# A change to a kernel

A Trainium2 kernel in raw Bass. Each change is traced through the code before it is run; then its result is given, and at the end why.

## The inputs

From the reference program:

~~~python
kernel_name = 'mk_sandwich_d2_jaxref_r8_1597f1'
~~~

The reference program's inputs, by name, type and shape:

~~~text
L0_attn_hidden_states: float32 [1, 2048, 256]
L0_attn_w_qa: float32 [192, 256]
L0_attn_q_a_ln_w: float32 [192]
L0_attn_w_qb: float32 [3072, 192]
L0_attn_w_kva: float32 [128, 256]
L0_attn_kv_a_ln_w: float32 [64]
L0_attn_w_kvb: float32 [4096, 64]
L0_attn_w_o: float32 [256, 2048]
L0_ffn_gate_weight: float32 [8, 256]
L0_ffn_gate_w: float32 [8, 176, 256]
L0_ffn_up_w: float32 [8, 176, 256]
L0_ffn_down_w: float32 [8, 256, 176]
L0_ffn_sh_gate_w: float32 [352, 256]
L0_ffn_sh_up_w: float32 [352, 256]
L0_ffn_sh_down_w: float32 [256, 352]
L1_attn_W_in: float32 [256, 256]
L1_attn_b_in: float32 [256]
L1_attn_W_gate: float32 [256, 256]
L1_attn_b_gate: float32 [256]
L1_attn_forget_lambda: float32 [256]
L1_ffn_wq_gate: int32 [704, 256]
L1_ffn_s_gate: float32 [704]
L1_ffn_wq_up: int32 [704, 256]
L1_ffn_s_up: float32 [704]
L1_ffn_wq_down: int32 [256, 704]
L1_ffn_s_down: float32 [256]
~~~

## The kernel

This version passes the check below. Parts that the changes do not touch are left out, as marked.

~~~python
from contextlib import ExitStack
import numpy as np
import concourse.bass as bass
from concourse import mybir
F32 = mybir.dt.float32
F32R = mybir.dt.float32r
BF16 = mybir.dt.bfloat16
F16 = mybir.dt.float16
I32 = mybir.dt.int32
ALU = mybir.AluOpType
ACT = mybir.ActivationFunctionType
AX = mybir.AxisListType
P = 128
T = 2048
D = 256
KD = D // P
NT = T // P
BT = 512
NB = T // BT
TPB = BT // P
H, QL, KVL, DN, DR, DV = 16, 192, 64, 128, 64, 128
DQ = KVL + DR
QD = QL + QL - P
LAT = QD + KVL + DR
# ... lines 25 to 28 left out
HG = 4
# ... lines 30 to 40 left out
class Chain:
    def __init__(self, eng, sem):
        self.eng, self.sem, self.n = eng, sem, 0
    def inc(self, ins):
        self.n += 1
        ins.then_inc(self.sem, 1)
    def wait(self):
        self.eng.wait_ge(self.sem, self.n)
def f(ap):
    return ap.bitcast(F32)
def build(nc, x, w_lat, w_qn, w_qpe, w_kn, w_v, w_o, q_ln, kv_ln, cos2, sin2, gw, wg, wu, wd, sel,
          l_in, l_gate, l_b, l_lam, qg, qu, qd, sg, su, sd, out):
    with ExitStack() as whole:
        sems = {}
        def sem(name):
            if name not in sems:
                sems[name] = whole.enter_context(nc.semaphore(name))
            return sems[name]
# ... lines 59 to 64 left out
        def sbr(ctx, name, shape, dt=F32):
            return sb(ctx, name, shape, dt, "right")
# ... lines 67 to 71 left out
        for name in ("deviation", "x_added", "w_lo", "w_hi", "w_lat_in", "rope_in", "absorbed_in", "x_turned",
                     "lat_projected", "xT_out", "squared", "lat_turned", "lat_out", "wvo_made", "wvo_hi", "pool_step",
                     "constants", "measured", "rms", "ln_folded", "dve_step", "normed", "lat_normed", "k_lo", "wvo_lo",
                     "wq_made", "wq_hi", "projected", "q_turned", "scored", "p_turned", "valued", "q_copied", "q_hi", "exped",
                     "p_hi", "roped", "q_lo", "maximum", "p_lo", "o_out", "o_lo", "o_turned", "y_read", "y_summed",
# ... lines 77 to 84 left out
        X = sb(whole, "X", [P, NT, D])
# ... lines 86 to 95 left out
        def pool_rsqrt(pool, ch, dst, src, eps, scale=1.0):
            ch.inc(pool.tensor_scalar(dst, src, scale, eps, ALU.mult, ALU.add))
            ch.wait()
            return pool.tensor_tensor(dst, dst, mhalf[:, 0:dst.shape[1]], ALU.pow)
        def measure(dve, ch, t, y):
            ch.inc(dve.bn_stats(stats[:, t, :], y))
            ch.wait()
            dve.bn_aggr(mv[:, t, :], stats[:, t, :]).then_inc(sem("measured"), 1)
        def add_normed(dve, ch, t, y, tmp):
            dve.wait_ge(sem("deviation"), t + 1)
            ch.inc(dve.scalar_tensor_tensor(out=nmr[:, t:t + 1], in0=mv[:, t, 0:1], scalar=-1.0, in1=rs[:, t:t + 1],
                                            op0=ALU.mult, op1=ALU.mult))
            ch.wait()
            dve.tensor_scalar(tmp, y, rs[:, t:t + 1], nmr[:, t:t + 1], ALU.mult, ALU.add).then_inc(sem("y_read"), 1)
            dve.wait_ge(sem("y_read"), t + 1)
            dve.tensor_tensor(X[:, t, :], X[:, t, :], tmp, ALU.add).then_inc(sem("x_added"), 1)
        def slot_of(raw, piece, n):
            shape = piece[0].shape
            if len(shape) == 2:
                return raw[:, n % SLOTS, 0:shape[1]]
            return raw[:, n % SLOTS, 0:shape[1] * shape[2]].rearrange("p (k n) -> p k n", k=shape[1])
        def load_pieces(sp, raw, pieces):
            for n, piece in enumerate(pieces):
                if n >= SLOTS:
                    sp.wait_ge(sem("w_lo"), n - SLOTS + 1)
                sp.dma_start(slot_of(raw, piece, n), piece[0]).then_inc(sem(f"w_in{n % SLOTS}"), 16)
        def piece_hi(act, raw, pieces, n):
            act.wait_ge(sem(f"w_in{n % SLOTS}"), 16 * (n // SLOTS + 1))
            act.activation(pieces[n][1], slot_of(raw, pieces[n], n), ACT.Copy).then_inc(sem("w_hi"), 1)
        def piece_lo(dve, raw, pieces, n):
            dve.wait_ge(sem("w_hi"), n + 1)
            dve.tensor_tensor(pieces[n][2], slot_of(raw, pieces[n], n), f(pieces[n][1]), ALU.subtract).then_inc(sem("w_lo"), 1)
        weights = whole.enter_context(ExitStack())
        with ExitStack() as att:
# ... lines 130 to 137 stand in the diff
            cs = sbr(heads_in, "cs", [P, NT, DR // 2])
            sn = sbr(heads_in, "sn", [P, NT, DR // 2])
            with ExitStack() as pre:
                wl = sbr(pre, "wl", [P, KD, LAT])
                wqn = sbr(pre, "wqn", [P, H, QD])
                wqp0 = sbr(pre, "wqp0", [P, H, DR])
                wqp1 = sbr(pre, "wqp1", [P, H, DR])
                wk = sbr(pre, "wk", [P, H, KVL])
                wv = sbr(pre, "wv", [P, H, KVL])
                wo = sbr(pre, "wo", [P, H, D])
                qln0 = sbr(pre, "qln0", [P, 1])
                qln1 = sbr(pre, "qln1", [P, 1])
                kln = sbr(pre, "kln", [P, KVL])
                ck = sbr(pre, "ck", [P, NT, DR])
                sk = sbr(pre, "sk", [P, NT, DR])
                xn = sbr(pre, "xn", [P, 3, D])
                xnT = sbr(pre, "xnT", [P, 3, KD, P])
                kpe = sbr(pre, "kpe", [P, 3, 2, DR])
                latn = sbr(pre, "latn", [P, 3, LAT])
                junk = sbr(pre, "junk", [P, 2, QL])
                ss = sbr(pre, "ss", [P, NT, 2])
                rr = sbr(pre, "rr", [P, NT, 2])
                rt = sbr(pre, "rt", [P, 3, DR])
                pt = [ps(pre, f"pt{b}", [P, 512]) for b in range(2)]
                pl = [ps(pre, f"pl{b}", [P, 512]) for b in range(3)]
                pk = [ps(pre, f"pk{b}", [P, 512]) for b in range(3)]
                with nc.Block() as block:
                    @block.sync
                    def _(sp):
                        for g in range(4):
                            sp.dma_start(X[:, 4 * g:4 * g + 4, :], x[:, 4 * g:4 * g + 4, :]).then_inc(sem(f"dma_x{g}"), 16)
# ... lines 169 to 176 left out
                    def _(act):
# ... lines 178 to 189 left out
                        for t in range(NT + 3):
# ... lines 191 to 195 left out
                            if 1 <= t < NT + 1:
                                u = t - 1
                                act.wait_ge(sem("lat_projected"), u + 1)
                                if u:
                                    act.wait_ge(sem("squared"), 2 * u)
                                act.activation(junk[:, 0], pl[u % 3][:, 0:QL], ACT.Square, accum_out=ss[:, u, 0:1]).then_inc(sem("squared"), 1)
                                act.activation(junk[:, 1, 0:KVL], pl[u % 3][:, QD:QD + KVL], ACT.Square,
                                               accum_out=ss[:, u, 1:2]).then_inc(sem("squared"), 1)
                            if t >= 3:
                                u = t - 3
                                act.wait_ge(sem("lat_turned"), u + 1)
                                act.activation(lT_hi[:, :, u * P:(u + 1) * P], pk[u % 3][:, 0:3 * P].rearrange("p (k n) -> p k n", k=3),
                                               ACT.Copy).then_inc(sem("lat_out"), 1)
                        for j in range(H // 2):
                            act.wait_ge(sem("wvo_made"), j + 1)
                            act.activation(Wvo_hi[0:64, j], pk[j % 3][0:64, 0:D], ACT.Copy).then_inc(sem("wvo_hi"), 1)
                            act.activation(Wvo_hi[64:128, j], pk[j % 3][64:128, D:2 * D], ACT.Copy).then_inc(sem("wvo_hi"), 1)
                        act.wait_ge(sem("absorbed_in"), 16 * 12)
                        heads_of = lambda w: w.rearrange("p (h d) -> p h d", d=DQ)
                        act.activation(heads_of(W0_hi[:])[:, :, KVL:DQ], wqp0[:], ACT.Identity, scale=qln0[:]).then_inc(sem("wq_hi"), 1)
                        act.activation(heads_of(W1[:])[:, :, KVL:DQ], wqp1[:], ACT.Identity, scale=qln1[:]).then_inc(sem("wq_hi"), 1)
                        for g in range(2):
                            act.wait_ge(sem("wq_made"), g + 1)
                            h8 = slice(8 * g, 8 * g + 8)
                            act.activation(heads_of(W0_hi[:])[:, h8, 0:KVL], pt[g][:].rearrange("p (h d) -> p h d", h=8), ACT.Identity,
                                           scale=qln0[:]).then_inc(sem("wq_hi"), 1)
                            act.activation(heads_of(W1[:])[:, h8, 0:KVL], pl[g][:].rearrange("p (h d) -> p h d", h=8), ACT.Identity,
                                           scale=qln1[:]).then_inc(sem("wq_hi"), 1)
                    @block.gpsimd
                    def _(pool):
                        ch = Chain(pool, sem("pool_step"))
                        pool.memset(mhalf[:], -0.5)
# ... lines 228 to 236 stand in the diff
                        ch.inc(pool.affine_select(out=identb[:], in_=identb[:], compare_op=ALU.not_equal, fill=1.0, base=0,
                                                  pattern=[[-1, P]], channel_multiplier=1))
                        ch.inc(pool.affine_select(out=maskb[:], in_=maskb[:], compare_op=ALU.is_ge, fill=MASKED, base=0,
                                                  pattern=[[-1, P]], channel_multiplier=1))
                        ch.wait()
                        pool.memset(rt[:], 0.0).then_inc(sem("constants"), 1)
                        def deviation(t):
                            pool.wait_ge(sem("measured"), t + 1)
                            pool_rsqrt(pool, ch, rs[:, t:t + 1], mv[:, t, 1:2], LN_EPS).then_inc(sem("deviation"), 1)
                        deviation(0)
                        deviation(1)
                        for t in range(NT):
                            if t + 2 < NT:
                                deviation(t + 2)
                            pool.wait_ge(sem("squared"), 2 * t + 2)
                            ch.inc(pool.tensor_scalar(rr[:, t, 0:1], ss[:, t, 0:1], 1.0 / QL, RMS_EPS, ALU.mult, ALU.add))
                            ch.inc(pool.tensor_scalar(rr[:, t, 1:2], ss[:, t, 1:2], 1.0 / KVL, RMS_EPS, ALU.mult, ALU.add))
                            ch.wait()
                            pool.tensor_tensor(rr[:, t, :], rr[:, t, :], mhalf[:, 0:2], ALU.pow).then_inc(sem("rms"), 1)
                            if t in (9, 11):
                                w = wv if t == 9 else wk
                                pool.wait_ge(sem("absorbed_in"), 16 * 12)
                                pool.tensor_tensor(w[:], w[:], kln[:].unsqueeze(1).to_broadcast([P, H, KVL]), ALU.mult).then_inc(sem("ln_folded"), 1)
                    @block.vector
                    def _(dve):
                        ch = Chain(dve, sem("dve_step"))
                        def variance(t):
                            if t % 4 == 0:
                                dve.wait_ge(sem(f"dma_x{t // 4}"), 16)
                            ch.inc(dve.bn_stats(stats[:, t, :], X[:, t, :]))
                            ch.wait()
                            dve.bn_aggr(mv[:, t, :], stats[:, t, :]).then_inc(sem("measured"), 1)
                        def normed(t):
# ... lines 270 to 272 left out
                            dve.tensor_scalar(xn[:, t % 3, :], X[:, t, :], mv[:, t, 0:1], rs[:, t:t + 1],
                                              ALU.subtract, ALU.mult).then_inc(sem("normed"), 1)
                        def rope(t):
# ... lines 276 to 281 left out
                            ch.inc(dve.tensor_copy(kp[:, 0], pl[t % 3][:, QD + KVL:LAT]))
                            ch.wait()
                            dve.tensor_tensor(r[:, 0:32], kp[:, 0, 32:64], sk[:, t, 0:32], ALU.mult).then_inc(sem("dve_step"), 1)
                            dve.tensor_tensor(r[:, 32:64], kp[:, 0, 0:32], sk[:, t, 32:64], ALU.mult).then_inc(sem("dve_step"), 1)
                            dve.tensor_tensor(kp[:, 1], kp[:, 0], ck[:, t, :], ALU.mult).then_inc(sem("dve_step"), 1)
                            ch.n += 3
                        def latents(t):
# ... lines 289 to 291 left out
                            ch.wait()
                            L, N = pl[t % 3], latn[:, t % 3]
                            ch.inc(dve.tensor_scalar(N[:, QD:QD + KVL], L[:, QD:QD + KVL], rr[:, t, 1:2], None, ALU.mult))
                            dve.tensor_tensor(N[:, QD + KVL:LAT], kpe[:, t % 3, 1], rt[:, t % 3], ALU.add)
                            dve.tensor_scalar(N[:, 0:QD], L[:, 0:QD], rr[:, t, 0:1], None, ALU.mult).then_inc(sem("lat_normed"), 1)
                            ch.wait()
                            ch.inc(dve.tensor_copy(c_hi[:, t, 0:KVL], N[:, QD:QD + KVL]))
                            ch.wait()
                            ch.inc(dve.tensor_tensor(c_lo[:, t, 0:KVL], N[:, QD:QD + KVL], c_hi[:, t, 0:KVL], ALU.subtract))
# ... lines 301 to 327 left out
                        w_lows(wqp0[:], wqp1[:], slice(0, H), slice(KVL, DQ))
                        for g in range(2):
                            dve.wait_ge(sem("wq_hi"), 2 * g + 4)
                            w_lows(pt[g][:].rearrange("p (h d) -> p h d", h=8), pl[g][:].rearrange("p (h d) -> p h d", h=8),
                                   slice(8 * g, 8 * g + 8), slice(0, KVL))
# ... lines 333 to 360 left out
                                transposed(t)
                            if t == 1:
                                pe.wait_ge(sem("w_lat_in"), 48)
                            if 1 <= t < NT + 1:
                                latents(t - 1)
                            if t >= 3:
                                turned(t - 3)
                        pe.wait_ge(sem("ln_folded"), 2)
                        pe.wait_ge(sem("k_lo"), NT)
                        for j in range(H // 2):
                            if j >= 3:
                                pe.wait_ge(sem("wvo_lo"), j - 2)
                            pair = wv[:, 2 * j:2 * j + 2, :]
                            pe.matmul(pk[j % 3][:, 0:D], pair, wo[:, 2 * j, :], start=True, stop=True)
                            pe.matmul(pk[j % 3][:, D:2 * D], pair, wo[:, 2 * j + 1, :], start=True, stop=True).then_inc(sem("wvo_made"), 1)
                        for g in range(2):
                            for j in range(8):
                                h = 8 * g + j
                                pe.matmul(pt[g][:, j * 64:(j + 1) * 64], wqn[:, h, 0:P], wk[:, h, :], start=True, stop=True)
                                m = pe.matmul(pl[g][:, j * 64:(j + 1) * 64], wqn[:, h, P:QD], wk[:, h, :], start=True, stop=True)
                            m.then_inc(sem("wq_made"), 1)
                phase_end()
            OR = 4
            O = sb(att, "O", [P, OR, H * KVL])
            with ExitStack() as loop:
                qs = sbr(loop, "qs", [P, 2, HG, DQ])
                qt = sbr(loop, "qt", [P, HG, DR])
                qT_hi = sbr(loop, "qT_hi", [P, 2, HG * P], F32R)
                qT_lo = sbr(loop, "qT_lo", [P, 2, HG * P], F32R)
                pr = sbr(loop, "pr", [P, RING, BT])
                pT_hi = sbr(loop, "pT_hi", [P, 4, BT], F16)
# ... lines 392 to 398 stand in the diff
                tmp = sbr(loop, "tmp", [P, 2, D])
                xn = sbr(loop, "xn", [P, 2, D])
                pS = [ps(loop, f"pS{b}", [P, BT]) for b in range(4)]
                pT = [ps(loop, f"pT{b}", [P, BT]) for b in range(2)]
                pO = ps(loop, "pO", [P, BT])
                pQ = ps(loop, "pQ", [P, BT])
                tiles_in_order = [t for k in range(NT // 2) for t in (NT - 1 - k, k)]
                NG = NT * H // HG
                groups = [(pair * 2 + side, g) for pair in range(NT // 2) for g in range(H // HG) for side in range(2)]
                NP = HG * NG
                tile_at = lambda p: tiles_in_order[groups[p // HG][0]]
                chunk = [(p, c, min(4, tile_at(p) + 1 - 4 * c)) for p in range(NP) for c in range(tile_at(p) // 4 + 1)]
                first = [next(n for n, k in enumerate(chunk) if k[0] == p) for p in range(NP)] + [len(chunk)]
                n_chunks = first[NP]
                LAG = 2
                plan = [("project", 0), ("turn", 0), ("project", 1)] + [("scores", k) for k in range(first[1])]
                later = []
                sums_due = []
                def pass_steps():
                    for entry in list(later):
                        entry[0] -= 1
                        if entry[0] <= 0:
                            plan.append(entry[1])
                            later.remove(entry)
                def one_behind():
                    at = state["behind"]
                    plan.append(("probs", at))
                    if at >= LAG:
                        values_planned(at - LAG)
                    state["behind"] += 1
                    pass_steps()
                def values_planned(at):
                    plan.append(("values", at))
                    p = chunk[at][0]
                    if at + 1 != first[p + 1] or p % HG != HG - 1:
                        return
                    u, g = groups[p // HG]
# ... lines 436 to 446 left out
                for p in range(1, NP):
                    n = first[p + 1] - first[p]
                    placed = False
                    for k in range(n):
                        if k == 0 and p % HG == 2 and sums_due and ("o_turn", (sums_due[0], 1)) in plan:
# ... lines 452 to 454 left out
                        if k == 0 and p % HG == 1 and p // HG + 1 < NG:
                            plan.append(("turn", p // HG + 1))
                        for _ in range(min(n, 2) if last else int(k < n - 2)):
                            one_behind()
                            if last and not placed:
                                placed = True
                                if p % HG == 3 and p // HG + 2 < NG:
                                    plan.append(("project", p // HG + 2))
# ... lines 463 to 476 left out
                with nc.Block() as block:
                    @block.tensor
                    def _(pe):
# ... lines 480 to 491 left out
                        def project(i):
                            bank_q_free(("project", i))
                            u, g = groups[i]
                            t = tiles_in_order[u]
                            sl = slice(t * P, (t + 1) * P)
                            ws = slice(g * HG * DQ, (g + 1) * HG * DQ)
# ... lines 498 to 501 left out
                        def turn(i):
                            bank_q_free(("turn", i))
                            pe.wait_ge(sem("roped"), i + 1)
                            for h in range(HG):
                                m = pe.transpose(pQ[:, h * P:(h + 1) * P], qs[:, i % 2, h], ident[:])
                            m.then_inc(sem("q_turned"), 1)
                        def scores(at):
                            p, c, n = chunk[at]
                            i, h = divmod(p, HG)
# ... lines 511 to 513 left out
                            if at >= 4:
                                pe.wait_ge(sem("exped"), at - 3)
# ... lines 516 to 520 left out
                            if c == tile_at(p) // 4:
                                pe.matmul(pS[at % 4][:, (n - 1) * P:n * P], identb[:], maskb[:], start=False, stop=False,
                                          skip_group_check=True)
# ... lines 524 to 530 left out
                        def probs(at):
                            pe.wait_ge(sem("exped"), at + 1)
                            o = bank_t(("probs", at))
                            for k in range(chunk[at][2]):
                                m = pe.transpose(o[:, k * P:(k + 1) * P], pr[:, at % RING, k * P:(k + 1) * P], ident[:])
                            m.then_inc(sem("t_turned"), 1)
                        def o_turn(a):
                            u, k = a
                            pe.wait_ge(sem("o_out"), groups.index((u, 2 * k + 1)) + 1)
                            o = bank_t(("o_turn", a))
                            for j in range(4):
                                m = pe.transpose(o[:, j * P:(j + 1) * P], O[:, u % OR, (4 * k + j) * P:(4 * k + j + 1) * P], ident[:])
                            m.then_inc(sem("t_turned"), 1)
                        def x_turn(u):
                            pe.wait_ge(sem("xn_made"), u + 1)
                            o = bank_t(("x_turn", u))
                            for k in range(KD):
                                m = pe.transpose(o[:, k * P:(k + 1) * P], xn[:, u % 2, k * P:(k + 1) * P], ident[:])
                            m.then_inc(sem("t_turned"), 1)
                        def sum_(u):
                            bank_q_free(("sum", u))
                            done = t_index["o_turn", (u, 1)] + 1
                            pe.wait_ge(sem("t_hi"), done)
                            pe.wait_ge(sem("t_lo"), done)
                            n = 0
                            for j in range(H // 2):
                                for a, w in ((OT_hi, Wvo_hi), (OT_hi, Wvo_lo), (OT_lo, Wvo_hi)):
                                    m = pe.matmul(pQ[:, 0:D], a[:, u % 2, j], w[:, j], start=(n == 0), stop=(n == 23))
                                    n += 1
                            m.then_inc(sem("y_summed"), 1)
                        def values(at):
                            p, c, n = chunk[at]
                            done = t_index["probs", at] + 1
                            pe.wait_ge(sem("t_hi"), done)
# ... lines 565 to 578 stand in the diff
                        for step, at in plan:
                            if step in steps:
                                steps[step](at)
                    @block.scalar
                    def _(act):
                        def q_out(i):
                            act.wait_ge(sem("projected"), i + 1)
                            if i >= 2:
                                act.wait_ge(sem("q_turned"), i - 1)
                            act.activation(qs[:, i % 2], pQ[:].rearrange("p (h d) -> p h d", h=HG), ACT.Copy, scale=SCALE).then_inc(sem("q_copied"), 1)
                        def q_hi(i):
                            act.wait_ge(sem("q_turned"), i + 1)
                            act.activation(qT_hi[:, i % 2], pQ[:], ACT.Copy).then_inc(sem("q_hi"), 1)
                        def exp(at):
                            p, c, n = chunk[at]
                            if c == 0:
                                act.wait_ge(sem("maximum"), p + 1)
# ... lines 596 to 602 stand in the diff
                            act.wait_ge(sem("t_turned"), n + 1)
                            src = pT[n % 2][:, 0:widths[what](a)]
                            if what == "probs":
                                if a >= 4:
                                    act.wait_ge(sem("valued"), a - 3)
                                act.activation(pT_hi[:, a % 4, 0:chunk[a][2] * P], src, ACT.Copy).then_inc(sem("t_hi"), 1)
                            elif what == "o_turn":
                                u, k = a
                                if u >= 2:
                                    act.wait_ge(sem("y_summed"), u - 1)
                                act.activation(OT_hi[:, u % 2, 4 * k:4 * k + 4], src.rearrange("p (j n) -> p j n", j=4),
                                               ACT.Copy).then_inc(sem("t_hi"), 1)
                            else:
                                sl = slice(tiles_in_order[a] * P, (tiles_in_order[a] + 1) * P)
                                act.activation(lT_hi[:, 0:KD, sl], src.rearrange("p (k n) -> p k n", k=KD), ACT.Copy).then_inc(sem("t_hi"), 1)
                        def y_out(u):
                            act.wait_ge(sem("y_summed"), u + 1)
                            if u >= 2:
                                act.wait_ge(sem("y_read"), u - 1)
                            act.activation(yb[:, u % 2], pQ[:, 0:D], ACT.Copy).then_inc(sem("y_copied"), 1)
                        def x_norm(u):
                            t = tiles_in_order[u]
                            act.wait_ge(sem("x_deviation"), u + 1)
                            if u >= 2:
                                act.wait_ge(sem("t_turned"), t_index["x_turn", u - 2] + 1)
                            act.activation(xn[:, u % 2, :], X[:, t, :], ACT.Identity, bias=nmr[:, t:t + 1],
                                           scale=rs[:, t:t + 1]).then_inc(sem("xn_made"), 1)
                        exped = 0
                        scored = first[1]
                        waiting = None
                        for step, at in plan:
                            if step == "scores":
                                while exped <= at - 4:
                                    exp(exped)
                                    exped += 1
# ... lines 638 to 641 left out
                            elif step in ("probs", "o_turn", "x_turn"):
                                while step == "probs" and exped <= at:
                                    exp(exped)
                                    exped += 1
                                t_hi((step, at))
                                if step == "probs" and exped < min(scored, n_chunks):
                                    exp(exped)
                                    exped += 1
# ... lines 650 to 654 left out
                            elif step == "sum":
                                if exped < n_chunks:
# ... lines 657 to 662 left out
                    def _(pool):
                        ch = Chain(pool, sem("pool_step"))
                        def rope(i):
                            pool.wait_ge(sem("q_copied"), i + 1)
                            q, t = qs[:, i % 2, :, KVL:DQ], tiles_in_order[groups[i][0]]
                            over = lambda table: table[:, t, :].unsqueeze(1).to_broadcast([P, HG, DR // 2])
                            ch.inc(pool.tensor_tensor(qt[:, :, 0:32], q[:, :, 32:64], over(sn), ALU.mult))
                            ch.inc(pool.tensor_tensor(qt[:, :, 32:64], q[:, :, 0:32], over(sn), ALU.mult))
                            ch.wait()
                            ch.inc(pool.tensor_tensor(q[:, :, 0:32], q[:, :, 0:32], over(cs), ALU.mult))
                            ch.inc(pool.tensor_tensor(q[:, :, 32:64], q[:, :, 32:64], over(cs), ALU.mult))
                            ch.wait()
                            pool.tensor_tensor(q[:, :, 0:32], q[:, :, 0:32], qt[:, :, 0:32], ALU.subtract)
                            pool.tensor_tensor(q[:, :, 32:64], q[:, :, 32:64], qt[:, :, 32:64], ALU.add).then_inc(sem("roped"), 1)
                        def deviation(u, stats_sem, out_sem):
                            t = tiles_in_order[u]
                            pool.wait_ge(sem(stats_sem), u + 1)
                            ch.inc(pool_rsqrt(pool, ch, rs[:, t:t + 1], mv[:, t, 1:2], LN_EPS))
                            ch.wait()
# ... lines 682 to 690 left out
                    def _(dve):
                        ch = Chain(dve, sem("dve_step"))
# ... lines 693 to 695 left out
                        def maximum(at):
                            p, c, n = chunk[at]
                            n_c = tile_at(p) // 4 + 1
                            if c == 0 and p >= 4:
                                dve.wait_ge(sem("exped"), first[p - 3])
                            dve.wait_ge(sem("scored"), at + 1)
                            whole_ = nmx[:, p % 4:p % 4 + 1]
                            if n_c == 1:
                                dve.tensor_reduce(whole_, pS[at % 4][:, 0:n * P], AX.X, ALU.max, negate=True).then_inc(sem("maximum"), 1)
                                return
                            ch.inc(dve.tensor_reduce(cmx[:, p % 2, c:c + 1], pS[at % 4][:, 0:n * P], AX.X, ALU.max))
                            if c == n_c - 1:
                                ch.wait()
                                dve.tensor_reduce(whole_, cmx[:, p % 2, 0:n_c], AX.X, ALU.max, negate=True).then_inc(sem("maximum"), 1)
                        def t_lo(step):
                            what, a = step
                            n = t_index[step]
                            dve.wait_ge(sem("t_hi"), n + 1)
                            src = pT[n % 2][:, 0:widths[what](a)]
                            if what == "probs":
                                w = chunk[a][2] * P
                                dve.tensor_tensor(pT_lo[:, a % 4, 0:w], src, pT_hi[:, a % 4, 0:w], ALU.subtract).then_inc(sem("t_lo"), 1)
                            elif what == "o_turn":
                                u, k = a
                                ks = slice(4 * k, 4 * k + 4)
                                dve.tensor_tensor(OT_lo[:, u % 2, ks], src.rearrange("p (j n) -> p j n", j=4), f(OT_hi[:, u % 2, ks]),
                                                  ALU.subtract).then_inc(sem("t_lo"), 1)
                            else:
                                sl = slice(tiles_in_order[a] * P, (tiles_in_order[a] + 1) * P)
                                dve.tensor_tensor(lT_lo[:, 0:KD, sl], src.rearrange("p (k n) -> p k n", k=KD), f(lT_hi[:, 0:KD, sl]),
                                                  ALU.subtract).then_inc(sem("t_lo"), 1)
# ... lines 727 to 738 stand in the diff
                            ch.inc(dve.bn_stats(stats[:, t, :], yb[:, u % 2]))
                            ch.wait()
                            dve.bn_aggr(mv[:, t, :], stats[:, t, :]).then_inc(sem("y_stats"), 1)
                        def y_add(u):
                            t = tiles_in_order[u]
                            dve.wait_ge(sem("y_deviation"), u + 1)
                            dve.tensor_scalar(tmp[:, u % 2], yb[:, u % 2], rs[:, t:t + 1], nmr[:, t:t + 1], ALU.mult,
                                              ALU.add).then_inc(sem("y_read"), 1)
                            dve.wait_ge(sem("y_read"), u + 1)
                            dve.tensor_tensor(X[:, t, :], X[:, t, :], tmp[:, u % 2], ALU.add).then_inc(sem("x_added"), 1)
                        def x_measure(u):
                            t = tiles_in_order[u]
                            dve.wait_ge(sem("x_added"), u + 1)
                            ch.inc(dve.bn_stats(stats[:, t, :], X[:, t, :]))
                            ch.wait()
                            dve.bn_aggr(mv[:, t, :], stats[:, t, :]).then_inc(sem("x_stats"), 1)
                        own_steps = {"y_measure": y_measure, "y_add": y_add, "x_measure": x_measure}
                        turned = None
                        for step, at in plan:
                            if step != "values" and turned is not None:
                                t_lo(turned)
                                turned = None
                            if step == "scores":
                                maximum(at)
                            elif step == "turn":
                                q_lo(at)
                            elif step in ("probs", "o_turn", "x_turn"):
                                turned = (step, at)
                            elif step == "values" and at + 1 in first and chunk[at][0] % HG == HG - 1:
                                o_out(chunk[at][0] // HG)
# ... lines 769 to 776 left out
            heads_in.close()
# ... lines 778 to 783 left out
        def turned_norm(xT_hi, xT_lo):
            with ExitStack() as c:
# ... lines 786 to 788 left out
                with nc.Block() as block:
                    @block.vector
                    def _(dve):
                        ch = Chain(dve, sem("dve_step"))
                        for t in range(NT):
                            ch.inc(dve.bn_stats(stats[:, t, :], X[:, t, :]))
                            if t:
                                dve.bn_aggr(mv[:, t - 1, :], stats[:, t - 1, :]).then_inc(sem("measured"), 1)
                            ch.wait()
# ... lines 798 to 802 left out
                    def _(pool):
                        ch = Chain(pool, sem("pool_step"))
                        for g in range(NT // 2):
                            ts = slice(2 * g, 2 * g + 2)
                            pool.wait_ge(sem("measured"), 2 * g + 2)
                            ch.inc(pool_rsqrt(pool, ch, rs[:, ts], mv[:, ts, 1], LN_EPS))
                            ch.wait()
                            ch.inc(pool.tensor_tensor(nmr[:, ts], mv[:, ts, 0], rs[:, ts], ALU.mult))
                            ch.wait()
# ... lines 812 to 820 left out
                    def _(act):
                        def normed(t):
# ... lines 823 to 825 left out
                            act.activation(xn[:, t % 4, :], X[:, t, :], ACT.Identity, bias=nmr[:, t:t + 1],
# ... lines 827 to 836 left out
        def gated_ffn(xT, wg_, wu_, wd_, n_m, rows, n_routed=0, selb=None, wT=None, g_scale=None, u_scale=None, store=False,
                      pieces=(), due=lambda n: ()):
            with ExitStack() as c:
# ... lines 840 to 855 left out
                with nc.Block() as block:
                    @block.tensor
                    def _(pe):
# ... lines 859 to 878 left out
                        def down(n):
# ... lines 880 to 885 left out
                            for q in range(TPB):
                                qs_ = slice(q * P, (q + 1) * P)
                                for j, (a, w) in enumerate(((h_hi, wd_[0]), (h_hi, wd_[1]), (h_lo, wd_[0]))):
                                    mm = pe.matmul(pY[q // 2][:, q % 2, :], a[0:r, n % 3, qs_], w[0:r, m, :],
                                                   start=(m == 0 and q % 2 == 0 and j == 0), stop=(m == n_m - 1 and j == 2),
                                                   skip_group_check=True)
# ... lines 892 to 939 left out
                    def _(dve):
                        ch = Chain(dve, sem("dve_step"))
# ... lines 942 to 980 left out
                    def _(sp):
                        load_pieces(sp, raw, pieces)
                        if store:
                            for tb in range(NB):
                                sp.wait_ge(sem("x_added"), TPB * (tb + 1))
                                sp.dma_start(out[:, tb * TPB:(tb + 1) * TPB, :], X[:, tb * TPB:(tb + 1) * TPB, :]).then_inc(sem("dma_out"), 16)
# ... lines 987 to 993 left out
        with ExitStack() as moe:
# ... lines 995 to 999 left out
            with ExitStack() as c:
# ... lines 1001 to 1004 left out
                S = sb(c, "S", [P, NT, NE])
# ... lines 1006 to 1015 left out
                with nc.Block() as block:
# ... lines 1017 to 1069 left out
                    def _(dve):
                        ch = Chain(dve, sem("dve_step"))
                        def step(ins):
                            ch.inc(ins)
                            ch.wait()
                        def wide(ap, n):
                            return ap.unsqueeze(3).to_broadcast([P, NT, n, n])
                        def ranks(dst, src, n):
                            mine, other = wide(src, n), src.unsqueeze(2).to_broadcast([P, NT, n, n])
                            a, b = cmp1[:, :, 0:n, 0:n], cmp2[:, :, 0:n, 0:n]
                            ch.inc(dve.tensor_tensor(a, other, mine, ALU.is_gt))
                            step(dve.tensor_tensor(b, other, mine, ALU.is_equal))
                            step(dve.tensor_tensor(b, b, tri[:, 0:n, 0:n].unsqueeze(1).to_broadcast([P, NT, n, n]), ALU.mult))
                            step(dve.tensor_tensor(a, a, b, ALU.add))
                            step(dve.tensor_reduce(dst, a, AX.X, ALU.add))
                        def over(ap, n=NE):
                            return ap.unsqueeze(2).to_broadcast([P, NT, n])
# ... lines 1087 to 1092 left out
                        step(dve.tensor_reduce(small[:, 0, :], L[:], AX.X, ALU.max))
                        dve.tensor_tensor(S[:], L[:], over(small[:, 0, :]), ALU.subtract).then_inc(sem("logits_less"), 1)
                        dve.wait_ge(sem("router_exp"), 1)
                        step(dve.tensor_reduce(small[:, 1, :], S[:], AX.X, ALU.add))
                        step(dve.reciprocal(small[:, 2, :], small[:, 1, :]))
                        step(dve.tensor_tensor(S[:], S[:], over(small[:, 2, :]), ALU.mult))
                        step(dve.tensor_reduce(G[:, 0], S[:].rearrange("p t (g e) -> p t g e", e=2), AX.X, ALU.max))
# ... lines 1100 to 1102 left out
                        step(dve.tensor_tensor(M[:].rearrange("p t (g e) -> p t g e", e=2), S[:].rearrange("p t (g e) -> p t g e", e=2),
                                               G[:, 1].unsqueeze(3).to_broadcast([P, NT, 4, 2]), ALU.mult))
# ... lines 1105 to 1126 left out
        with ExitStack() as lru:
            with ExitStack() as c:
# ... lines 1129 to 1141 left out
                with nc.Block() as block:
# ... lines 1143 to 1174 left out
                    def _(act):
# ... lines 1176 to 1178 left out
                        for n, (tb, e, w) in enumerate(gates):
                            act.wait_ge(sem("gate_summed"), n + 1)
                            dst = (si, al)[w][:, e, tb * BT:(tb + 1) * BT]
                            act.activation(dst, pg[n % 4][:], ACT.Sigmoid, bias=lb[:, w, e:e + 1]).then_inc(sem("gated"), 1)
# ... lines 1183 to 1190 left out
                        for e in range(KD):
                            act.wait_ge(sem("one_less"), e + 1)
                            act.activation(be[:, e, :], be[:, e, :], ACT.Sqrt, bias=eps[:]).then_inc(sem("beta"), 1)
                        for t in range(NT):
# ... lines 1195 to 1197 left out
                            act.activation(tmp[:, t % 4], py[t % 4][:, 0:D], ACT.Identity, bias=nmr[:, t:t + 1],
                                           scale=rs[:, t:t + 1]).then_inc(sem("y_normed"), 1)
                    @block.gpsimd
                    def _(pool):
                        pool.memset(eps[:], 1e-6).then_inc(sem("eps_ready"), 1)
                        ch = Chain(pool, sem("pool_step"))
                        for k, raw in enumerate(integers):
                            pool.wait_ge(sem(f"w_in{k}"), 16)
                            less = pool.tensor_scalar(f(raw[:]), raw[:], -ZERO_POINT, None, ALU.add)
                            if k == 2:
                                ch.inc(less)
                                ch.wait()
                                pool.wait_ge(sem("w_in3"), 16)
                                less = pool.tensor_tensor(f(raw[:]), f(raw[:]), sdb[:].unsqueeze(1).to_broadcast([P, NFQ, D]), ALU.mult)
# ... lines 1212 to 1215 left out
                        for t in range(NT):
                            pool.wait_ge(sem("measured"), t + 1)
                            ch.inc(pool_rsqrt(pool, ch, rs[:, t:t + 1], mv[:, t, 1:2], LN_EPS))
                            ch.wait()
                            pool.tensor_scalar(nmr[:, t:t + 1], mv[:, t, 0:1], rs[:, t:t + 1], -1.0, ALU.mult, ALU.mult).then_inc(sem("deviation"), 1)
                    @block.vector
                    def _(dve):
                        ch = Chain(dve, sem("dve_step"))
                        def step(ins):
                            ch.inc(ins)
                            ch.wait()
# ... lines 1227 to 1230 left out
                        step(dve.tensor_scalar(z[:, 2, :], z[:, 0, :], 2.0, None, ALU.add))
                        step(dve.reciprocal(z[:, 2, :], z[:, 2, :]))
# ... lines 1233 to 1235 left out
                        for k in range(LOG1P_TERMS - 1, 0, -1):
                            step(dve.scalar_tensor_tensor(out=z[:, 4, :], in0=z[:, 4, :], scalar=1.0 / (2 * k + 1), in1=z[:, 3, :],
                                                          op0=ALU.add, op1=ALU.mult))
                        step(dve.scalar_tensor_tensor(out=z[:, 4, :], in0=z[:, 4, :], scalar=1.0, in1=z[:, 2, :],
                                                      op0=ALU.add, op1=ALU.mult))
                        step(dve.tensor_scalar(z[:, 0, :], lam[:], 0.0, -LRU_C, ALU.max, ALU.mult))
                        dve.scalar_tensor_tensor(out=z[:, 5, :], in0=z[:, 4, :], scalar=-2.0 * LRU_C, in1=z[:, 0, :],
                                                 op0=ALU.mult, op1=ALU.add).then_inc(sem("lambda_out"), 1)
                        for e in range(KD):
                            step(dve.tensor_tensor(xs[:, e, :], f(xT[0][:, e, :]), f(xT[1][:, e, :]), ALU.add))
                        for n, (tb, e, w) in enumerate(gates):
                            if w == 0:
                                ts = slice(tb * BT, (tb + 1) * BT)
                                dve.wait_ge(sem("gated"), n + 1)
                                ch.inc(dve.tensor_tensor(si[:, e, ts], si[:, e, ts], xs[:, e, ts], ALU.mult))
                        for e in range(KD):
# ... lines 1252 to 1255 left out
                            dve.tensor_scalar(be[:, e, :], be[:, e, :], -1.0, 1.0, ALU.mult, ALU.add).then_inc(sem("one_less"), 1)
                        for e in range(KD):
                            dve.wait_ge(sem("beta"), e + 1)
                            step(dve.tensor_tensor(be[:, e, :], be[:, e, :], si[:, e, :], ALU.mult))
                            dve.tensor_tensor_scan(xs[:, e, :], al[:, e, :], be[:, e, :], 0.0, ALU.mult, ALU.add).then_inc(sem("scanned"), 1)
                        for t in range(NT + 3):
# ... lines 1262 to 1264 left out
                            if t >= 3:
                                u = t - 3
                                dve.wait_ge(sem("y_normed"), u + 1)
                                dve.tensor_tensor(X[:, u, :], X[:, u, :], tmp[:, u % 4], ALU.add).then_inc(sem("x_added"), 1)
# ... lines 1269 to 1271 left out
def kernel(**inputs):
# ... lines 1273 to 1280 left out
    w_kvb = a["L0_attn_w_kvb"].reshape(H, DN + DV, KVL)
# ... lines 1282 to 1323 left out
~~~

## The check

Each version is built for the chip and then run in the instruction-level simulator with its race detector on. The run must end, and the outputs must be finite and agree with the reference within bounds. A version can fail by a data race, a semaphore race, a deadlock, NaN or inf, wrong values, a read of memory that it has not written, or a refusal by the build. The simulator fills memory that was never written with NaN and refuses most reads of bytes that still belong to an earlier tile.

## Change 1, to the kernel above

~~~diff
--- before.py
+++ after.py
@@ -130,8 +130,8 @@
             Wvo_hi = sb(att, "Wvo_hi", [P, H // 2, D], F32R)
             Wvo_lo = sb(att, "Wvo_lo", [P, H // 2, D], F32R)
             heads_in = att.enter_context(ExitStack())
-            c_hi = sbr(heads_in, "c_hi", [P, NT, 66], F16)
-            c_lo = sbr(heads_in, "c_lo", [P, NT, 66], F16)
+            c_both = sbr(heads_in, "c_both", [P, NT, 2 * KVL], F16)
+            c_hi, c_lo = c_both[:, :, 0:KVL], c_both[:, :, KVL:2 * KVL]
             W0_hi = sbr(heads_in, "W0_hi", [P, H * DQ], F32R)
             W0_lo = sbr(heads_in, "W0_lo", [P, H * DQ], F32R)
             W1 = sbr(heads_in, "W1", [P, H * DQ], F32R)
@@ -228,9 +228,6 @@
                         pool.memset(ident[:], 0.0)
                         ch.inc(pool.memset(identb[:], 0.0))
                         ch.inc(pool.memset(maskb[:], 0.0))
-                        pool.memset(c_hi[:, :, 64:65], 1.0)
-                        pool.memset(c_hi[:, :, 65:66], 0.0)
-                        ch.inc(pool.memset(c_lo[:, :, 64:66], 0.0))
                         ch.wait()
                         ch.inc(pool.affine_select(out=ident[:], in_=ident[:], compare_op=ALU.not_equal, fill=1.0, base=0,
                                                   pattern=[[-1, P]], channel_multiplier=1))
@@ -392,7 +389,9 @@
                 pT_lo = sbr(loop, "pT_lo", [P, 4, BT], F16)
                 cmx = sbr(loop, "cmx", [P, 2, 4])
                 nmx = sbr(loop, "nmx", [P, 4])
-                rl = sbr(loop, "rl", [P, 2, HG])
+                part = sbr(loop, "part", [P, 8, 4])
+                rl = sbr(loop, "rl", [P, 2, 2, HG])
+                both = sbr(loop, "both", [P, 2, HG, KVL])
                 OT_hi = sbr(loop, "OT_hi", [P, 2, H // 2, P], F32R)
                 OT_lo = sbr(loop, "OT_lo", [P, 2, H // 2, P], F32R)
                 yb = sbr(loop, "yb", [P, 2, D])
@@ -565,14 +564,13 @@
                             pe.wait_ge(sem("t_lo"), done)
                             if c == 0 and p % HG == 0 and p:
                                 pe.wait_ge(sem("o_out"), p // HG)
-                            o = pO[:, p % HG * (KVL + 1):(p % HG + 1) * (KVL + 1)]
+                            o = pO[:, p % HG * 2 * KVL:(p % HG + 1) * 2 * KVL]
                             for k in range(n):
                                 ks = slice(k * P, (k + 1) * P)
                                 j = 4 * c + k
                                 hi, lo = pT_hi[:, at % 4, ks], pT_lo[:, at % 4, ks]
-                                pe.matmul(o, hi, c_hi[:, j, 0:KVL + 1], start=(j == 0), stop=False)
-                                pe.matmul(o, hi, c_lo[:, j, 0:KVL + 1], start=False, stop=False)
-                                m = pe.matmul(o, lo, c_hi[:, j, 0:KVL + 1], start=False, stop=(j == tile_at(p)))
+                                pe.matmul(o, hi, c_both[:, j], start=(j == 0), stop=(j == tile_at(p)))
+                                m = pe.matmul(o[:, 0:KVL], lo, c_hi[:, j], start=False, stop=(j == tile_at(p)), skip_group_check=True)
                             m.then_inc(sem("valued"), 1)
                         steps = {"project": project, "turn": turn, "scores": scores, "probs": probs, "values": values,
                                  "o_turn": o_turn, "sum": sum_, "x_turn": x_turn}
@@ -596,7 +594,7 @@
                             if at >= RING:
                                 act.wait_ge(sem("t_turned"), t_index["probs", at - RING] + 1)
                             act.activation(pr[:, at % RING, 0:n * P], pS[at % 4][:, 0:n * P], ACT.Exp,
-                                           bias=nmx[:, p % 4:p % 4 + 1]).then_inc(sem("exped"), 1)
+                                           bias=nmx[:, p % 4:p % 4 + 1], accum_out=part[:, p % 8, c:c + 1]).then_inc(sem("exped"), 1)
                         def t_hi(step):
                             what, a = step
                             n = t_index[step]
@@ -727,12 +725,18 @@
                         def o_out(i):
                             u, g = groups[i]
                             dve.wait_ge(sem("valued"), first[HG * (i + 1)])
-                            o = pO[:, 0:HG * (KVL + 1)].rearrange("p (h d) -> p h d", h=HG)
-                            r = rl[:, i % 2, :]
-                            ch.inc(dve.reciprocal(r, o[:, :, KVL]))
+                            o = pO[:].rearrange("p (h d) -> p h d", h=HG)
+                            total, r, s_ = rl[:, i % 2, 0, :], rl[:, i % 2, 1, :], both[:, i % 2]
+                            n_c = tiles_in_order[u] // 4 + 1
+                            ch.inc(dve.tensor_reduce(total, part[:, HG * i % 8:HG * i % 8 + HG, 0:n_c], AX.X, ALU.add))
+                            ch.inc(dve.tensor_copy(s_, o[:, :, KVL:2 * KVL]))
+                            ch.wait()
+                            dve.reciprocal(r, total).then_inc(sem("dve_step"), 1)
+                            dve.tensor_tensor(s_, o[:, :, 0:KVL], s_, ALU.add).then_inc(sem("dve_step"), 1)
+                            ch.n += 2
                             ch.wait()
                             dve.tensor_tensor(O[:, u % OR, g * HG * KVL:(g + 1) * HG * KVL].rearrange("p (h d) -> p h d", h=HG),
-                                              o[:, :, 0:KVL], r.unsqueeze(2).to_broadcast([P, HG, KVL]), ALU.mult).then_inc(sem("o_out"), 1)
+                                              s_, r.unsqueeze(2).to_broadcast([P, HG, KVL]), ALU.mult).then_inc(sem("o_out"), 1)
                         def y_measure(u):
                             t = tiles_in_order[u]
                             dve.wait_ge(sem("y_copied"), u + 1)
~~~

### Trace

1. The diff, in order.
   - `c_hi` and `c_lo` become halves of F16 `c_both` [P,16,128].
   - Three Pool memsets of the old columns 64:66 go.
   - `part` [P,8,4] and `both` [P,2,4,64] are added, and `rl` doubles.
   - `values` writes 128-column slots of bank `pO` with two matmuls instead of three.
   - `exp` gains `accum_out=part[:, p % 8, c:c + 1]`.
   - `o_out` sums `part`, copies the second half of each slot, adds, and multiplies by the reciprocal.

2. `c_both`. Are both halves written before `values` reads them? `latents` writes `c_hi[:, t, 0:KVL]` and `c_lo[:, t, 0:KVL]` for every t in the earlier block. The halves are exactly 64 wide. The old ones column had one printed reader, the `KVL + 1` slices, and all of those changed. Bytes: 2*16*66*2 = 4224 become 16*128*2 = 4096.

3. Removed memsets. The remaining `ch.wait()` still follows the counted `identb` and `maskb` memsets, and `ident` precedes them on Pool as before. `Chain.n` falls together with its increments, so no target is stale.

4. Space. `part` takes 128 B, `rl` grows 32 B, `both` takes 2048 B, and `c_both` gives back 128 B: about 2 KiB more. `RING` and several buffers are left out, so the total cannot be formed.

5. PSUM. The slots are 4*128 = 512 fp32, one whole bank. At j=0 the `hi` matmul has start set, clears the bank's bits and writes 128 columns; `lo` then adds onto columns 0:64, whose bits are set. At j=1 both add. Head 1's start clears head 0's bits, but head 0 has finished and its data stays, as the Trainium skill's PSUM page states. At j=15 `hi` stops and `lo` follows with start=False and `skip_group_check=True`. That page says last_mm behaves as flag 0, so the addition still happens. Columns 64:128 hold hi*c_lo, and 0:64 hold hi*c_hi + lo*c_hi: the same three products.

6. `o_out` operands. `tensor_reduce` takes [P,4,n_c] to [P,4]. n_c = tile//4+1 gives 4 for tile 15 and 1 for tile 0, matching `chunk`. The add has one PSUM input and one SBUF input, which is legal. Two increments plus a wait come before the reciprocal and the add, then `ch.n += 2` matches two more, and the wait closes the RAW on `r` and `s_`. Both `pO` reads complete before the `o_out` increment, which PE awaits before the next group's first matmul. Slot i%2 of `both` is reused at i+2, whose `valued` wait depends on PE having waited `o_out` for i+1.

7. `part`, write before read. The `accum_out` is one [P,1] fp32 column per chunk, as `ss` is used earlier without initialisation. `probs` waits `exped >= at + 1`, `values` follows on PE, and DVE waits `valued >= first[HG * (i + 1)]`. That direction is ordered. Values are right too: the sum of exp replaces the ones-column sum.

8. `part`, reuse. Head p+8 overwrites head p's columns. Is exp of head 4i+8 ordered after the reduce in `o_out(i)`? Take i=0. Tiles alternate 15, 0, so heads 0..3 have 4 chunks and heads 4..7 have 1: first[4]=16, first[8]=20. Chunk 20 writes `part[:, 0, 0:1]`, which `o_out(0)` reads after chunk 15's values.

9. Candidate closer: `act.wait_ge(sem("maximum"), p + 1)`. The plan starts with head 0's four score chunks, and each later head advances `behind` by its own n (4: 1,1,0,2; 1: 1). At the start of p=8, `behind` is first[8]-4 = 16, so values are planned through 16-1-2 = 13. If scores(20) is planned before that trip's `one_behind`, `maximum(20)` precedes `o_out(0)` in DVE's stream. Even after it, values reach only 14. This wait does not cover the read.

10. Candidate closer: `values(16)` makes PE wait `o_out >= 1`. It is planned right after probs(18), so it precedes probs(19). An exp(20) issued after t_hi of probs 19 would be ordered through `t_turned`. After t_hi of probs 18 it would not be: probs(18) follows only values(15), and values(15) finishing is what releases `o_out(0)`, not what completes it.

11. How far ahead does ACT run exp? After probs 0 it has issued exp 0 and 1, a lead of one. At scores(at) it runs `while exped <= at - 4`. For p=1, k=3, at=7 and `behind` is 2 if the append stands before the `one_behind` calls, so exped reaches 4: a lead of two. Each later probs step adds one exp, keeping that lead, and exp(20) is then issued after t_hi of probs 18. The append line is left out; were it after those calls, this trip would not reach a lead of two. The `sum` branch opens with `if exped < n_chunks:`, whose body is also left out, and may add to the lead.

12. Other waits before exp(20). t_hi(18) waits `valued >= 15`, one short of chunk 15 and silent about `o_out(0)`. The ring wait concerns `t_turned` of probs 20-RING, which is earlier still. `maximum` guards `nmx` by `exped`, and no corresponding wait guards `part`. With a lead of two, the ACT write and the DVE read are unordered. The pattern recurs wherever a one-chunk group follows a large one, pairs 0 to 3. When group i+1 has at least 8 chunks the distance is ample at this lead.

13. Deadlock: no wait target moved beyond its producers. Numerics, PSUM bits and operands close. The main remaining fault is the WAR on `part`: eight head slots cover two groups, while exp can enter the third group before the first group's sum is read. It rests partly on where the scores step is appended, so it is likely rather than certain. The forecast is a data race between exp's accumulator write and the `tensor_reduce` of `part`.

Verdict before the run: it fails with a data race (chance of passing: 42 in 100).

### Result

The version failed with a data race.

~~~text
RaceCondition: Single-core race (core 0)
WRITE(part_1) without proper synchronization with prior op READ(part_1) which is DVE instruction #1175, but this WRITE is only synchronized with DVE instructions through #1174.
Prior Instruction I-22525 : DVE TensorReduce wait:S[valued]>=316 out=[dt.float32@rl_1_set:[[16, 128], [1, 4]]] in=[dt.float32@part_1_set:[[32, 128], [4, 4], [1, 4]]] op=AluOpType.add axis=AxisListType.X  update:S[dve_step]++1
Current Instruction I-17784 : ACT Activation wait:S[t_turned]>=333 out=[dt.float32@pr_1_set:[[4096, 128], [1, 512]], dt.float32@part_1_set:[[32, 128], [1, 1]]] in=[dt.float32@pS0_1_set:[[512, 128], [1, 512]], dt.float32@nmx_1_set:[[4, 128], [1, 1]], 1, 0] func=ActivationFunctionType.Exp  update:S[exped]++1
~~~

## Trying a fix

Step 12 found this fault: nothing guards `part`. The message's `valued>=316` is `first[124]`, so the reader is `o_out(30)`; the ACT write is likely exp(320), p=128, slot 0. There `maximum(322)` precedes `o_out(30)` on DVE. ACT must await that `o_out` before reusing the slots; a wait needs no space.

~~~diff
--- before.py
+++ after.py
@@ -592,4 +592,6 @@
                             if c == 0:
                                 act.wait_ge(sem("maximum"), p + 1)
+                                if p >= 8:
+                                    act.wait_ge(sem("o_out"), p // HG - 1)
                             if at >= RING:
                                 act.wait_ge(sem("t_turned"), t_index["probs", at - RING] + 1)
~~~

For p=128 the target is 31, the increment of `o_out(30)`, which follows its reduce. The risk is deadlock: `o_out(30)` needs values(315), planned after probs(317). That needs exps only through 318, and DVE needs t_hi only through 316 before it. exp(320) likely follows both, because its maximum needs scores(322). Larger groups leave more distance. The left-out `sum` body and any hidden later fault remain the doubt. Chance of passing: 88 in 100.

The patched version passed the check.

The run confirms that the added `o_out` wait cures the race on `part`; the patched version was not run on a chip. The eight slots and the accumulated sum stay. Only p=128 likely needed the wait; heads with `p % HG` nonzero repeat their group's target. "`maximum(322)` precedes `o_out(30)` on DVE" is stated flatly but guesses at where the left-out line appends scores; only likely is warranted.

## Why change 1 failed

The rule comes from the message and the code: a write by one engine needs a wait or a barrier that covers the earlier read by another engine. Before the change the row sum was the ones column of `pO`, which PE rewrote only after its own `o_out` wait; `exp` wrote no buffer that `o_out` read. A chip is exposed too, since the Trainium skill's overview calls unsynchronised access by independent engines a real hazard; an early write would corrupt the sum.

The trace in hindsight. Right buffer, right pair of operations and right missing guard, but the wrong instance. Step 9, "This wait does not cover the read", is false for head 8: `maximum` rises once per head, so `exp(20)` needs chunk 23's maximum, which DVE runs after values 15 and `o_out(0)`. Step 10's "After t_hi of probs 18 it would not be" falls with it, and so does step 12's "the ACT write and the DVE read are unordered" as said of `exp(20)`. Step 12's "The pattern recurs" in "pairs 0 to 3" is too wide: of those groups only group 30, the last large one of pair 3, is exposed, as far as the printed plan lines show. Four-chunk heads are covered; group 30 followed by three-chunk head 128 is not. Step 11 rested on the left-out append of scores; #1174 and #1175 standing next to each other make its choice, append first, likely. Step 12's "no corresponding wait guards `part`" names the true gap, and a wait there was enough for the patched version to pass.

To carry over. When a kernel gains a rotating accumulator written by one engine and read late by another, find a wait that covers the last read before reuse. Count when each semaphore really rises, and test every change in chunks per head, not just the first groups.
